# A change to a kernel

A Trainium2 kernel in Tile for eight cores. Each change is traced through the code before it is run; then its result is given, and at the end why.

## The inputs

From the reference program:

~~~python
kernel_name = 'mk_cond_resid_d4_seqx_r4_20ee24'
~~~

The reference program's inputs, by name, type and shape, before any split over the cores:

~~~text
x: bfloat16 [4, 512, 512]
cond_2048: bfloat16 [4, 512]
L0_cond_W_emb: bfloat16 [512, 1024]
L0_cond_b_emb: bfloat16 [1024]
L0_cond_g_norm: bfloat16 [512]
L0_cond_W_qkv: bfloat16 [512, 1536]
L0_cond_g_q: bfloat16 [32]
L0_cond_g_k: bfloat16 [32]
L0_cond_W_out: bfloat16 [512, 512]
L1_cond_W_ih: bfloat16 [512, 1536]
L1_cond_W_hh: bfloat16 [512, 1536]
L1_cond_b_ih: bfloat16 [1536]
L1_cond_b_hh: bfloat16 [1536]
L3_cond_b: bfloat16 [512]
~~~

## The kernel

This version passes the check below. Parts that the changes do not touch are left out, as marked.

~~~python
import math
import concourse.bass as bass
from concourse import libnrt, mybir
from concourse.libnrt import PhysicalAddress
from concourse.masks import make_identity
import concourse.replica_groups as rgs
BF = mybir.dt.bfloat16
F32 = mybir.dt.float32
AF = mybir.ActivationFunctionType
OP = mybir.AluOpType
ET = mybir.EngineType
GROUPS = [list(range(8))]
NIT = 6
MAX_STEP2 = 0.01
REC_LO, REC_HI = 1e-30, 1e25
def input_shard_spec():
    return {}
def _bits(mask):
    return bin(mask).count("1")
def slow_path(nc, tc, ins, out, cp, pp, v):
    ident, epsx, vT, gqk, bsum, diag, hsel, hselT = (v[n] for n in ("ident", "epsx", "vT", "gqk", "bsum", "diag", "hsel", "hselT"))
    wemb, wqkv, wout, wih, whh, brow = (v[n] for n in ("wemb", "wqkv", "wout", "wih", "whh", "brow"))
    vr = nc.values_load(v["oki"][:], min_val=0, max_val=128)
    with tc.If(vr < 128, label="slow"):
        with tc.sbuf_pool(name="slow", bufs=1) as sp:
            def psum(shape, dt, name):
                return pp.tile(shape, dt, name=name, tag="pk", bufs=3)
            x = ins["x"]
            xr = v["xr"]
            xs = v["xs"]
            st = sp.tile([128, 8], F32, name="s_st")
            h = sp.tile([128, 4], F32, name="s_h")
            hb = sp.tile([128, 4], BF, name="s_hb")
            s8 = sp.tile([128, 8], F32, name="s_s8")
            xn = v["xnT"]
            kqt = v["qx"][:].rearrange("p m a t -> p (m a t)").rearrange("p (c m t) -> p c m t", c=2, m=4)
            sq = sp.tile([128, 512], BF, name="s_sq")
            rr = v["lnr"][:, 0:512]
            rb = v["rkq"][:, 0:512]
            vv = v["kh"]
            pr = sp.tile([128, 512], BF, name="s_pr")
            pt = sp.tile([128, 512], BF, name="s_pt")
            sm = sp.tile([128, 2], F32, name="s_sm")
            oo = v["kraw"]
            oT = v["ev"][1][:].rearrange("p r d -> p (r d)").rearrange("p (m t) -> p m t", m=4)
            x1 = v["ev"][2][:].rearrange("p r d -> p (r d)").rearrange("p (m t) -> p m t", m=4)
            gi = sp.tile([128, 12, 512], BF, name="s_gi")
            g1 = sp.tile([128, 12], F32, name="s_g1")
            hh = v["xs"]
            x2 = v["vS"][:].rearrange("p a h e -> p (a h e)")[:, 0:2072].rearrange("p (m t) -> p m t", m=4)
            ob = sq
            nc.vector.memset(x2, 0.0)
            with tc.For_i(0, 4, 1) as b:
                nc.sync.dma_start(xr[:], x[bass.ds(b, 1)].rearrange("o (i p) d -> p (o i) d", p=128))
                nc.vector.tensor_copy(h[:], vT[:, bass.ds(b * 4, 4)])
                nc.vector.tensor_copy(hb[:], h[:])
                pe = psum([128, 8], F32, "s_pe")
                for m in range(8):
                    for k in range(4):
                        nc.tensor.matmul(pe[:, m:m + 1], wemb[:, k, m * 128:(m + 1) * 128], hb[:, k:k + 1], start=(k == 0), stop=(k == 3))
                nc.vector.tensor_tensor(s8[:], pe[:], vT[:, 16:24], OP.add)
                nc.vector.scalar_tensor_tensor(s8[:, 0:4], s8[:, 0:4], 1.0, vT[:, 24:28], OP.add, OP.mult)
                for i in range(4):
                    nc.scalar.activation(sq[:], xr[:, i, :], AF.Square, accum_out=st[:, i:i + 1])
                nc.scalar.activation(st[:, 4:8], st[:, 0:4], AF.Ln, bias=epsx[:], scale=1.0 / 512)
                nc.scalar.activation(st[:, 4:8], st[:, 4:8], AF.Exp, scale=-0.5)
                for i in range(4):
                    nc.vector.tensor_scalar(xs[:, i, :], xr[:, i, :], st[:, 4 + i:5 + i], None, OP.mult)
                for m in range(4):
                    p = psum([128, 512], BF, "s_p")
# ... lines 71 to 73 left out
                for c in range(2):
                    acc = pp.tile([16, 512], F32, name="s_acc", tag="po", bufs=1)
# ... lines 76 to 128 left out
                for c in range(12):
                    p = psum([128, 512], F32, "s_p")
                    for k in range(4):
                        nc.tensor.matmul(p[:], wih[:, k, c * 128:(c + 1) * 128], x1[:, k, :], start=(k == 0), stop=(k == 3))
                    nc.vector.tensor_scalar(gi[:, c, :], p[:], bsum[:, c:c + 1], None, OP.add)
                with tc.For_i(0, 512, 1) as t:
                    p = psum([128, 12], F32, "s_p")
                    for c in range(12):
                        for k in range(4):
                            nc.tensor.matmul(p[:, c:c + 1], whh[:, k, c * 128:(c + 1) * 128], hb[:, k:k + 1], start=(k == 0), stop=(k == 3))
                    gt = gi[:, :, bass.ds(t, 1)].rearrange("p c o -> p (c o)")
                    nc.vector.tensor_tensor(g1[:, 0:8], p[:, 0:8], gt[:, 0:8], OP.add)
                    nc.vector.tensor_tensor(g1[:, 8:12], p[:, 8:12], vT[:, 48:52], OP.add)
                    nc.scalar.activation(g1[:, 0:8], g1[:, 0:8], AF.Sigmoid)
                    nc.vector.tensor_tensor(g1[:, 8:12], g1[:, 8:12], g1[:, 0:4], OP.mult)
                    nc.vector.tensor_tensor(g1[:, 8:12], g1[:, 8:12], gt[:, 8:12], OP.add)
                    nc.scalar.activation(g1[:, 8:12], g1[:, 8:12], AF.Tanh)
                    nc.vector.tensor_tensor(h[:], h[:], g1[:, 8:12], OP.subtract)
                    nc.vector.tensor_tensor(h[:], h[:], g1[:, 4:8], OP.mult)
                    nc.vector.tensor_tensor(h[:], h[:], g1[:, 8:12], OP.add)
                    nc.vector.tensor_copy(hb[:], h[:])
                    nc.vector.tensor_copy(hh[:, :, bass.ds(t, 1)].rearrange("p c o -> p (c o)"), h[:])
                nc.vector.tensor_tensor(x2[:, :, 6:518], hh[:], x1, OP.add)
                with tc.For_i(0, 4, 1) as i:
                    p = psum([128, 512], F32, "s_p")
                    for m in range(4):
                        for j in range(7):
                            nc.tensor.matmul(p[:, m * 128:(m + 1) * 128], x2[:, m, bass.ds(i * 128 + j, 128)], diag[:, j, m, :], start=(j == 0), stop=(j == 6))
                    nc.vector.tensor_tensor(ob[:], p[:], brow[:], OP.add)
                    nc.sync.dma_start(out[bass.ds(b, 1), bass.ds(i * 128, 128), :].rearrange("o p d -> p (o d)"), ob[:])
def kernel(tc, ins, outs):
    nc = tc.nc
    out = outs[0]
    x = ins["x"]
    pid = nc.partition_id()
    b = pid // 2
    half = pid % 2
    with tc.sbuf_pool(name="const", bufs=1) as cp, tc.sbuf_pool(name="work", bufs=2) as wk, \
            tc.psum_pool(name="psum", bufs=1) as pp, \
            tc.manual_schedule(engines={ET.PE, ET.Activation, ET.DVE, ET.Pool, ET.SP}):
        def bank(shape, dt, tag, name):
            return pp.tile(shape, dt, name=name, tag=tag, bufs={"ps": 4, "po": 1, "pk": 3}[tag])
        wemb = cp.tile([128, 4, 1024], BF, name="wemb")
        we_src = ins["L0_cond_W_emb"].rearrange("(k p) n -> p k n", p=128)
        nc.sync.dma_start(wemb[:, 0:2, :], we_src[:, 0:2, :])
        xr = cp.tile([128, 4, 512], BF, name="xr")
        nc.sync.dma_start(xr[:, 0:2, :], x[bass.ds(b, 1), bass.ds(half * 256, 256), :].rearrange("o (i p) d -> p (o i) d", p=128))
        nc.sync.dma_start(xr[:, 2:4, :], x[bass.ds(b, 1), bass.ds(256 - half * 256, 256), :].rearrange("o (i p) d -> p (o i) d", p=128))
        vrow = cp.tile([54, 128], BF, name="vrow")
        nc.scalar.dma_start(vrow[0:16, :], ins["cond_2048"].rearrange("b (k p) -> (b k) p", p=128))
        nc.scalar.dma_start(vrow[16:24, :], ins["L0_cond_b_emb"].rearrange("(k p) -> k p", p=128))
        nc.scalar.dma_start(vrow[24:28, :], ins["L0_cond_g_norm"].rearrange("(k p) -> k p", p=128))
        nc.scalar.dma_start(vrow[28:40, :], ins["L1_cond_b_ih"].rearrange("(k p) -> k p", p=128))
        nc.gpsimd.dma_start(vrow[40:52, :], ins["L1_cond_b_hh"].rearrange("(k p) -> k p", p=128))
        nc.gpsimd.dma_start(vrow[52:53, :].rearrange("o (a d) -> o a d", a=4), ins["L0_cond_g_q"][:].unsqueeze(0).unsqueeze(0).to_broadcast([1, 4, 32]))
        nc.gpsimd.dma_start(vrow[53:54, :].rearrange("o (a d) -> o a d", a=4), ins["L0_cond_g_k"][:].unsqueeze(0).unsqueeze(0).to_broadcast([1, 4, 32]))
        nc.sync.dma_start(wemb[:, 2:4, :], we_src[:, 2:4, :])
        wqkv = cp.tile([128, 4, 1536], BF, name="wqkv")
        wq_src = ins["L0_cond_W_qkv"].rearrange("(k p) n -> p k n", p=128)
        for s in (1, 0, 2):
            nc.sync.dma_start(wqkv[:, :, s * 512:(s + 1) * 512], wq_src[:, :, s * 512:(s + 1) * 512])
        wout = cp.tile([128, 4, 512], BF, name="wout")
        nc.sync.dma_start(wout[:], ins["L0_cond_W_out"].rearrange("(k p) n -> p k n", p=128))
        wih = cp.tile([128, 4, 1536], BF, name="wih")
        nc.sync.dma_start(wih[:], ins["L1_cond_W_ih"].rearrange("(k p) n -> p k n", p=128))
        whh = cp.tile([128, 4, 1536], BF, name="whh")
        nc.sync.dma_start(whh[:], ins["L1_cond_W_hh"].rearrange("(k p) n -> p k n", p=128))
        brow = cp.tile([128, 512], BF, name="brow")
        nc.sync.dma_start(brow[:], ins["L3_cond_b"][:].unsqueeze(0).to_broadcast([128, 512]))
        epsx = cp.tile([128, 1], F32, name="epsx")
        nc.vector.memset(epsx[:], 1e-6)
        warm = cp.tile([128, 1], F32, name="warm")
        nc.scalar.activation(warm[:], epsx[:], AF.Abs_reciprocal_sqrt)
        ident = cp.tile([128, 128], BF, name="ident")
        make_identity(nc, ident[:])
        hsel = cp.tile([128, 4, 16], BF, name="hsel")
        nc.vector.memset(hsel[:], 0.0)
        for m in range(4):
            for a in range(4):
                nc.vector.memset(hsel[a * 32:a * 32 + 32, m, 4 * m + a:4 * m + a + 1], 1.0)
        hselT = cp.tile([16, 4, 128], BF, name="hselT")
        onec = cp.tile([128, 1], BF, name="onec")
        nc.vector.memset(onec[:], 1.0)
        sel = cp.tile([128, 2], F32, name="sel")
        nc.vector.memset(sel[:, 0:1], 1.0)
        nc.vector.memset(sel[:, 1:2], 0.0)
        ev = [cp.tile([128, 8, 256], BF, name=f"ev{i}") for i in range(4)] + [cp.tile([6, 8, 256], BF, name=f"eve{i}") for i in range(2)] + [cp.tile([1, 8, 6], BF, name="evf")]
        qx = cp.tile([128, 4, 4, 256], BF, name="qx")
        x2 = [cp.tile([128, 2, 268], BF, name=f"x2_{hb}") for hb in range(2)]
        bhnb = cp.tile([128, 4, 128], BF, name="bhnb")
        nc.vector.memset(qx[:].rearrange("p a b c -> p (a b c)"), 0.0)
        vS = cp.tile([128, 4, 16, 33], BF, name="vS")
        nc.gpsimd.memset(vS[:, :, :, 32:33], 1.0)
        vT = cp.tile([128, 54], F32, name="vT")
        embT = cp.tile([128, 4], BF, name="embT")
        h0 = cp.tile([128, 4], F32, name="h0")
        h0m = cp.tile([128, 4], F32, name="h0m")
        m0 = cp.tile([128, 1], F32, name="m0")
        m1 = cp.tile([128, 1], F32, name="m1")
        sc = cp.tile([128, 4], F32, name="sc")
        sh = cp.tile([128, 4], F32, name="sh")
        gqk = cp.tile([128, 1], F32, name="gqk")
        bsum = cp.tile([128, 12], F32, name="bsum")
        xnT = cp.tile([128, 4, 512], BF, name="xnT")
        oR = cp.tile([128, 2, 512], BF, name="oR")
        oT = cp.tile([128, 4, 256], BF, name="oT")
        x1T = cp.tile([128, 4, 256], BF, name="x1T")
        ssq = cp.tile([128, 4], F32, name="ssq")
        rstd = cp.tile([128, 4], F32, name="rstd")
        xs = cp.tile([128, 4, 512], BF, name="xs")
        pw = bank([128, 128], F32, "pk", "pw")
        def keep_warm(n):
            for _ in range(n):
                nc.tensor.matmul(pw[:], ident[:], ident[:], start=True, stop=True)
        keep_warm(18)
        pv = bank([128, 54], BF, "po", "pv")
        nc.tensor.transpose(pv[:], vrow[:], ident[0:54, 0:54])
        for i in range(4):
            junk = wk.tile([128, 512], BF, name="junk")
            if i % 2:
                nc.scalar.activation(junk[:], xr[:, i, :], AF.Square, accum_out=ssq[:, i:i + 1])
            else:
                nc.vector.scalar_tensor_tensor(junk[:], xr[:, i, :], 1.0, xr[:, i, :], OP.mult, OP.mult, accum_out=ssq[:, i:i + 1])
        nc.scalar.activation(rstd[:], ssq[:], AF.Abs_reciprocal_sqrt, bias=epsx[:], scale=1.0 / 512)
        nc.vector.tensor_copy(vT[:], pv[:])
        nc.vector.tensor_copy(h0[:], vT[:, bass.ds(b * 4, 4)])
        nc.vector.tensor_copy(embT[:], h0[:])
        for i in range(4):
            nc.vector.tensor_scalar(xs[:, i, :], xr[:, i, :], rstd[:, i:i + 1], None, OP.mult)
        pts = [bank([128, 512], BF, "ps", f"pt{m}") for m in range(4)]
        keep_warm(20)
        for i in range(4):
            for m in range(4):
                nc.tensor.transpose(pts[m][:, i * 128:(i + 1) * 128], xs[:, i, m * 128:(m + 1) * 128], ident[:])
        pe_ = bank([128, 8], F32, "pk", "pe_")
        for m in range(8):
            for k in range(4):
                nc.tensor.matmul(pe_[:, m:m + 1], wemb[:, k, m * 128:(m + 1) * 128], embT[:, k:k + 1], start=(k == 0), stop=(k == 3))
        keep_warm(8)
        nc.vector.tensor_copy(m0[:], sel[:, bass.ds(half, 1)])
        nc.vector.tensor_scalar(m1[:], m0[:], -1.0, 1.0, OP.mult, OP.add)
        nc.vector.tensor_scalar(gqk[:], vT[:, 52:53], vT[:, 53:54], 1.0 / math.sqrt(32.0), OP.mult, OP.mult)
        nc.vector.tensor_scalar(h0m[:], h0[:], m0[:], None, OP.mult)
        nc.vector.tensor_tensor(bsum[:, 0:8], vT[:, 28:36], vT[:, 40:48], OP.add)
        nc.vector.tensor_copy(bsum[:, 8:12], vT[:, 36:40])
        ss8 = cp.tile([128, 8], F32, name="ss8")
        nc.vector.tensor_tensor(ss8[:], pe_[:], vT[:, 16:24], OP.add)
        nc.vector.scalar_tensor_tensor(sc[:], ss8[:, 0:4], 1.0, vT[:, 24:28], OP.add, OP.mult)
        nc.vector.tensor_copy(sh[:], ss8[:, 4:8])
        for m in range(4):
            if m % 2:
                nc.scalar.activation(xnT[:, m, :], pts[m][:], AF.Identity, scale=sc[:, m:m + 1], bias=sh[:, m:m + 1])
            else:
                nc.vector.tensor_scalar(xnT[:, m, :], pts[m][:], sc[:, m:m + 1], sh[:, m:m + 1], OP.mult, OP.add)
        kh = cp.tile([128, 4, 512], BF, name="kh")
        kraw = cp.tile([128, 4, 512], BF, name="kraw")
        qraw = cp.tile([128, 4, 256], BF, name="qraw")
        lnr = cp.tile([16, 768], F32, name="lnr")
        rkq = cp.tile([16, 768], BF, name="rkq")
        pT_ = bank([16, 4, 128], BF, "po", "pT_")
        for m in range(4):
            nc.tensor.transpose(pT_[:, m, :], hsel[:, m, :], ident[:])
        nc.vector.tensor_copy(hselT[:], pT_[:])
        ssk = bank([16, 512], F32, "ps", "ssk")
        ssq_ = bank([16, 256], F32, "ps", "ssq_")
        pend = []
        for m in range(4):
            for raw, n, col, acc in ((kraw, 512, 512, ssk), (qraw, 256, 0, ssq_)):
                pk = bank([128, 512], F32, "pk", "pk")
                for k in range(4):
                    nc.tensor.matmul(pk[:, 0:n], wqkv[:, k, col + m * 128:col + (m + 1) * 128], xnT[:, k, 0:n], start=(k == 0), stop=(k == 3))
                sq = wk.tile([128, n], BF, name=f"sq{n}")
                nc.scalar.activation(sq[:], pk[:, 0:n], AF.Square)
                nc.vector.tensor_copy(raw[:, m, :], pk[:, 0:n])
                pend.append((acc, m, sq))
                if len(pend) > 2:
                    acc_, m_, sq_ = pend.pop(0)
                    nc.tensor.matmul(acc_[:], hsel[:, m_, :], sq_[:], start=(m_ == 0), stop=(m_ == 3))
        def vp(i):
            pvv = bank([128, 512], F32, "pk", "pvv")
            for k in range(4):
                nc.tensor.matmul(pvv[:], xnT[:, k, i * 128:(i + 1) * 128], wqkv[:, k, 1024:1536], start=(k == 0), stop=(k == 3))
            nc.vector.tensor_copy(vS[:, i, :, 0:32], pvv[:].rearrange("p (h d) -> p h d", d=32))
        vp(0)
        for acc_, m_, sq_ in pend:
            nc.tensor.matmul(acc_[:], hsel[:, m_, :], sq_[:], start=(m_ == 0), stop=(m_ == 3))
        nc.scalar.activation(rkq[:, 0:512], ssk[:], AF.Abs_reciprocal_sqrt, bias=epsx[0:16], scale=1.0 / 32)
        nc.scalar.activation(rkq[:, 512:768], ssq_[:], AF.Abs_reciprocal_sqrt, bias=epsx[0:16], scale=1.0 / 32)
        nc.scalar.activation(warm[:], epsx[:], AF.Exp)
        vp(1)
        def nrm(m):
            pb = bank([128, 512], F32, "pk", "pb")
            nc.tensor.matmul(pb[:], hselT[:, m, :], rkq[:, 0:512], start=True, stop=True)
            nc.vector.tensor_tensor(kh[:, m, :], kraw[:, m, :], pb[:], OP.mult)
            pb2 = bank([128, 256], F32, "pk", "pb2")
            nc.tensor.matmul(pb2[:], hselT[:, m, :], rkq[:, 512:768], start=True, stop=True)
            qh = wk.tile([128, 256], BF, name="qh")
            nc.vector.scalar_tensor_tensor(qh[:], qraw[:, m, :], gqk[:], pb2[:], OP.mult, OP.mult)
            for a in range(4):
                nc.vector.tensor_copy(qx[a * 32:a * 32 + 32, m, a, :], qh[a * 32:a * 32 + 32, :])
        pTs = {}
        def scores(p, hf):
            m = p // 2
            for kk in (2 * hf, 2 * hf + 1):
                ps = bank([128, 2, 256], F32, "ps", "ps")
                nc.tensor.matmul(ps[:], kh[:, m, kk * 128:(kk + 1) * 128], qx[:, m, 2 * (p % 2):2 * (p % 2) + 2, :], start=True, stop=True)
                pTs[p, kk] = wk.tile([128, 2, 256], BF, name="pT", bufs=12)
                nc.scalar.activation(pTs[p, kk][:], ps[:], AF.Exp)
        po = {}
        recs = cp.tile([128, 4, 2, 4, 1], F32, name="recs")
        def pvm(p):
            m = p // 2
            if p % 2 == 0:
                po[m] = bank([128, 2, 4, 33], F32, "po", "po")
            for h in (2 * p, 2 * p + 1):
                for q in range(2):
                    for kt in range(4):
                        nc.tensor.matmul(po[m][:, q, h % 4, :], pTs[p, kt][:, h % 2, q * 128:(q + 1) * 128], vS[:, kt, h, :], start=(kt == 0), stop=(kt == 3))
            if p % 2 == 1:
                rec = recs[:, m]
                nc.vector.reciprocal(rec, po[m][:, :, :, 32:33])
                for q in range(2):
                    nc.vector.tensor_tensor(oR[:, q, m * 128:(m + 1) * 128].rearrange("p (h d) -> p h d", d=32), po[m][:, q, :, 0:32], rec[:, q].to_broadcast([128, 4, 32]), OP.mult)
        def otr(m):
            pt = bank([128, 256], BF, "pk", "pto")
            for q in range(2):
                nc.tensor.transpose(pt[:, q * 128:(q + 1) * 128], oR[:, q, m * 128:(m + 1) * 128], ident[:])
            nc.vector.tensor_copy(oT[:, m, :], pt[:])
        p1s = []
        def p1mm(m, lhsT, rhs, cs=slice(0, 256), start=False, stop=False):
            nc.tensor.matmul(p1s[m // 2][:, m % 2, cs], lhsT, rhs, start=start, stop=stop)
        def p1x():
            for i in range(2):
                p1s.append(bank([128, 2, 256], F32, "pk", f"p1_{i}"))
            for m in range(4):
                for q in range(2):
                    p1mm(m, xr[:, q, m * 128:(m + 1) * 128], ident[:], slice(q * 128, (q + 1) * 128), start=(m % 2 == 0 and q == 0))
        def p1k(k):
            for m in range(4):
                p1mm(m, wout[:, k, m * 128:(m + 1) * 128], oT[:, k, :], stop=(k == 3 and m == 1))
                if m == k:
                    p1mm(m, ident[:], oT[:, k, :], stop=(k == 3))
        nrm(0)
        fill = {0: [lambda: vp(2)], 1: [lambda: vp(3), lambda: nrm(1)], 3: [lambda: nrm(2)], 5: [lambda: nrm(3)], 7: [p1x], 8: [lambda: otr(0)], 10: [lambda: p1k(0)],
                12: [lambda: otr(1)], 14: [lambda: p1k(1)], 16: [lambda: otr(2)]}
        for p in range(8):
            fill.setdefault(2 * p + 3, []).append(lambda p=p: pvm(p))
        fill[17].append(lambda: p1k(2))
        for n in range(18):
            if n < 16:
                scores(n // 2, n % 2)
            for f in fill.get(n, ()):
                f()
        otr(3)
        p1k(3)
        nc.scalar.activation(x1T[:, 0:2, :], p1s[0][:], AF.Identity)
        nc.vector.tensor_copy(x1T[:, 2, :], p1s[1][:, 0, :])
        nc.scalar.activation(x1T[:, 3, :], p1s[1][:, 1, :], AF.Identity)
        for m in range(4):
            nc.gpsimd.tensor_copy(bhnb[:, m, :], vT[:, 48 + m:49 + m].to_broadcast([128, 128]))
        gi = [[cp.tile([128, 2, 256], BF, name=f"gi{g}_{hb}") for hb in range(2)] for g in range(3)]
        bhn = vT[:, 48:52]
        H = [[cp.tile([128, 2, 257], BF, name=f"H{hb}{i}") for i in range(2)] for hb in range(2)]
        cin = cp.tile([128, 2 * NIT, 2], F32, name="cin")
        NX = 2 * (NIT - 1)
        recv = [cp.tile([128, 2], BF, name=f"recv{i}") for i in range(NX)]
        send = [cp.tile([128, 2], BF, name=f"send{i}") for i in range(NX)]
        for t in recv:
            nc.gpsimd.memset(t[:], 0.0)
        oS = [cp.tile([128, 256], BF, name=f"oS{i}") for i in range(4)] + [cp.tile([6, 256], BF, name=f"oSe{i}") for i in range(2)] + [cp.tile([1, 6], BF, name="oSf")]
        diag = cp.tile([128, 7, 4, 128], BF, name="diag")
        u = cp.tile([128, 4, 4], F32, name="u")
        vt = cp.tile([128, 7, 4], F32, name="vt")
        tmp4 = cp.tile([128, 4], F32, name="tmp4")
# ... lines 403 to 423 left out
        with tc.collective(replica_groups=GROUPS, shared_outs=[r[:] for r in recv] + [e[:] for e in ev], sems=NX + 8) as cc:
            def exchange(i, src):
                for arm in tc.SwitchCoreId([ET.Pool], n=256):
                    peer = rgs.get_hbm_peer(arm.pa)
                    if arm.logical % 2 == 0:
                        cc.remote_dma(recv[i][:], src, remote_sem=cc.sems[i], pid=peer.peer_pid, routing_id=peer.peer_routing_id, dma_engine_mask=peer.peer_dma_mask)
                    else:
                        cc.wait_inc(cc.sems[i], _bits(peer.peer_dma_mask), acquire=[recv[i][:]])
            NP = 2 * NIT
            RN, Z = {}, {}
            def traj(p):
                return H[p % 2][(p // 2) % 2]
            def mm(dst, lhsT, rhs, start=False):
                nc.tensor.matmul(dst, lhsT, rhs, start=start, stop=True, skip_group_check=True)
            def acc_rn(p, g, src, j):
                hb, k = p % 2, 2 * (src % 2) + j
                for c in range(4):
                    c0 = (c // 2) * 1024 + (2 * hb + c % 2) * 128
                    mm(RN[hb, g][:, c, :], whh[:, k, c0:c0 + 128], traj(src)[:, j, g * 128:g * 128 + 128])
            def acc_z(p, g, src):
                hb = p % 2
                for j in range(2):
                    k = 2 * (src % 2) + j
                    for jo in range(2):
                        c0 = 512 + (2 * hb + jo) * 128
                        mm(Z[hb][:, g, jo, :], whh[:, k, c0:c0 + 128], traj(src)[:, j, g * 128:g * 128 + 128])
            def own_id(p, g, parts=(0, 1)):
                hb = p % 2
                cs = slice(g * 128, (g + 1) * 128)
                if p < 4:
                    RN[hb, g] = bank([128, 4, 128], F32, "ps", "rn")
                    if g == 0:
                        Z[hb] = bank([128, 2, 2, 128], F32, "pk", "zz")
                if 0 in parts:
                    mm(RN[hb, g][:, 0:2, :], ident[:], gi[0][hb][:, :, cs], start=True)
                    mm(RN[hb, g][:, 2:4, :], ident[:], bhnb[:, 2 * hb:2 * hb + 2, :])
                if 1 in parts:
                    mm(Z[hb][:, g], ident[:], gi[1][hb][:, :, cs], start=(g == 0))
            def own_acc(p, g, parts=(0, 1)):
                if 0 in parts:
                    for j in range(2):
                        acc_rn(p, g, p - 2, j)
                if 1 in parts:
                    acc_z(p, g, p - 2)
            def own(p, g):
                for part in range(2):
                    own_id(p, g, (part,))
                    own_acc(p, g, (part,))
            pgs, r0, hn0, zc0, z0, nn0 = ({} for _ in range(6))
            def gate_mm(gate, hb, tag):
                pg = pgs[gate, hb] = bank([128, 2, 256], F32, tag, "pg")
                for j in range(2):
                    c = gate * 4 + 2 * hb + j
                    for k in range(4):
                        nc.tensor.matmul(pg[:, j, :], wih[:, k, c * 128:(c + 1) * 128], x1T[:, k, :], start=(k == 0), stop=(k == 3))
            def gate_ev(gate, hb, act):
                for j in range(2):
                    c = gate * 4 + 2 * hb + j
                    if act:
                        nc.scalar.activation(gi[gate][hb][:, j, :], pgs[gate, hb][:, j, :], AF.Identity, bias=bsum[:, c:c + 1])
                    else:
                        nc.vector.tensor_scalar(gi[gate][hb][:, j, :], pgs[gate, hb][:, j, :], bsum[:, c:c + 1], None, OP.add)
            def r_0(hb):
                r0[hb] = wk.tile([128, 2, 256], BF, name="r0")
                nc.scalar.activation(r0[hb][:], gi[0][hb][:], AF.Sigmoid)
            def hn_0(hb, src):
                hn0[hb] = wk.tile([128, 2, 256], BF, name="hn0")
                for j in range(2):
                    nc.vector.scalar_tensor_tensor(hn0[hb][:, j, :], r0[hb][:, j, :], bhn[:, 2 * hb + j:2 * hb + j + 1], src[:, j, :], OP.mult, OP.add)
            def z_0(hb):
                zc0[hb] = wk.tile([128, 2, 256], BF, name="zc0")
                z0[hb] = wk.tile([128, 2, 256], F32, name="z0")
                nc.scalar.activation(zc0[hb][:], gi[1][hb][:], AF.Sigmoid, scale=-1.0)
                nc.scalar.activation(z0[hb][:], gi[1][hb][:], AF.Sigmoid)
            def nn_0(hb, bias):
                nn0[hb] = wk.tile([128, 2, 256], BF, name="nn0")
                if bias:
                    for j in range(2):
                        c = 8 + 2 * hb + j
                        nc.scalar.activation(nn0[hb][:, j, :], hn0[hb][:, j, :], AF.Tanh, bias=bsum[:, c:c + 1])
                else:
                    nc.scalar.activation(nn0[hb][:], hn0[hb][:], AF.Tanh)
            def scan_0(hb):
                nc.gpsimd.tensor_copy(H[hb][0][:, :, 0], h0m[:, 2 * hb:2 * hb + 2])
                bb = wk.tile([128, 2, 256], BF, name="bb0")
                for j in range(2):
                    nc.vector.tensor_tensor(bb[:, j, :], zc0[hb][:, j, :], nn0[hb][:, j, :], OP.mult)
                    nc.vector.tensor_tensor_scan(H[hb][0][:, j, 1:257], z0[hb][:, j, :], bb[:, j, :], h0m[:, 2 * hb + j:2 * hb + j + 1], OP.mult, OP.add)
            st = {}
            def ew_a(p, g):
                pr, pz, pn = RN[p % 2, g][:, 0:2, :], Z[p % 2][:, g], RN[p % 2, g][:, 2:4, :]
                r = wk.tile([128, 2, 128], BF, name="r", bufs=3)
                z = wk.tile([128, 2, 128], F32, name="z", bufs=3)
                zc = wk.tile([128, 2, 128], BF, name="zc", bufs=3)
                hn = wk.tile([128, 2, 128], BF, name="hn", bufs=3)
                nn = wk.tile([128, 2, 128], BF, name="nn", bufs=3)
# ... lines 520 to 526 left out
            def ew_b(p, g):
                z, zc, nn = st[p, g]
                bb = wk.tile([128, 2, 128], BF, name="bb", bufs=3)
                nc.vector.tensor_tensor(bb[:], zc[:], nn[:], OP.mult)
                st[p, g] = (z, bb)
            def ew_s(p, g, j):
                z, bb = st[p, g]
                D = traj(p)
                init = cin[:, p, j:j + 1] if g == 0 else D[:, j, 128:129]
                nc.vector.tensor_tensor_scan(D[:, j, 1 + g * 128:129 + g * 128], z[:, j, :], bb[:, j, :], init, OP.mult, OP.add)
            def carry_in(p):
                hb = p % 2
                nc.gpsimd.tensor_scalar(cin[:, p, :], recv[p - 2][:], m1[:], None, OP.mult)
                nc.gpsimd.tensor_tensor(cin[:, p, :], cin[:, p, :], h0m[:, 2 * hb:2 * hb + 2], OP.add)
                if p < NP - 1:
                    nc.gpsimd.tensor_copy(traj(p)[:, :, 0], cin[:, p, :])
            def carry_out(p):
                nc.gpsimd.tensor_copy(send[p][:], traj(p)[:, :, 256])
                exchange(p, send[p][:])
            def resid(hb, lo, eng, js=slice(0, 2)):
                eng.tensor_tensor(x2[hb][:, js, 6 + lo:134 + lo], traj(NP - 2 + hb)[:, js, 1 + lo:129 + lo], x1T[:, 2 * hb + js.start:2 * hb + js.stop, lo:lo + 128], OP.add)
            def conv_mm(pc, hb, i, jm, first, last):
                for j in range(7):
                    nc.tensor.matmul(pc, x2[hb][:, jm, i * 128 + j:i * 128 + j + 128], diag[:, j, 2 * hb + jm, :], start=(first and j == 0), stop=(last and j == 6))
            pcs = {}
            def conv(hb, i, tag):
                pc = pcs[hb, i] = bank([128, 256], F32, tag, "pc")
                nc.tensor.matmul(pc[:], ident[:], brow[:, hb * 256:hb * 256 + 256], start=True, stop=False)
                for jm in range(2):
                    conv_mm(pc[:, jm * 128:jm * 128 + 128], hb, i, jm, False, jm == 1)
            def conv_ev(hb, i):
                nc.scalar.activation(oS[2 * hb + i][:], pcs[hb, i][:], AF.Identity)
            def edge_mm(hb, tag):
                pf = pcs[hb, 2] = bank([6, 256], F32, tag, "pf")
                for jm in range(2):
                    for j in range(6):
                        nc.tensor.matmul(pf[:, jm * 128:(jm + 1) * 128], x2[hb][:, jm, 256 + j:262 + j], diag[:, j, 2 * hb + jm, :], start=(jm == 0 and j == 0), stop=(jm == 1 and j == 5))
            def edge_ev(hb):
                nc.scalar.activation(oS[4 + hb][:], pcs[hb, 2][:], AF.Identity)
            es = [kraw[0:6, 2 * hb:2 * hb + 2, :].rearrange("p a (c d) -> p (a c) d", c=2) for hb in range(2)]
            def edge_sum(hb):
                nc.vector.tensor_tensor(es[hb], ev[2 * hb][0:6, :, :].rearrange("p (b h) d -> h p b d", h=2)[1], ev[4 + hb][:].rearrange("p (b h) d -> h p b d", h=2)[0], OP.add)
            def edge_store(hb):
                nc.sync.dma_start(ov[0, 1, 0:6, :, hb * 256:hb * 256 + 256], es[hb], cond=(pid == 0))
            vmax = cp.tile([128, 6], F32, name="vmax")
            vok = cp.tile([128, 6], BF, name="vok")
            dh = {}
            def guard(hb, g):
                d = dh[hb, g] = wk.tile([128, 2, 128], BF, name="dh", bufs=4)
                cs = slice(1 + g * 128, 129 + g * 128)
                nc.vector.tensor_tensor(d[:], traj(NP - 2 + hb)[:, :, cs], traj(NP - 4 + hb)[:, :, cs], OP.subtract)
            def guard_sq(hb, g):
                d = dh[hb, g]
                nc.scalar.activation(d[:], d[:], AF.Square, accum_out=vmax[:, 2 * hb + g:2 * hb + g + 1])
            def guard_softmax():
                ra = recs[:].rearrange("p a b c d -> p (a b c d)")
                nc.vector.tensor_reduce(vmax[:, 4:5], ra, mybir.AxisListType.X, OP.max)
                nc.vector.tensor_reduce(vmax[:, 5:6], ra, mybir.AxisListType.X, OP.min)
                nc.vector.tensor_scalar(vok[:, 4:5], vmax[:, 4:5], REC_HI, None, OP.is_le)
                nc.vector.tensor_scalar(vok[:, 5:6], vmax[:, 5:6], REC_LO, None, OP.is_ge)
            def verdict():
                nc.vector.tensor_scalar(vok[:, 0:4], vmax[:, 0:4], MAX_STEP2, None, OP.is_le)
                pf = bank([1, 6], F32, "po", "pf")
                nc.tensor.matmul(pf[:], onec[:], vok[:], start=True, stop=True)
                nc.vector.tensor_copy(oS[6][:], pf[:])
            def gather(*cs):
                for arm in tc.SwitchCoreId([ET.Pool], n=256):
                    r = arm.logical % 8
                    dst = libnrt.logical_to_physical_core_id(arm.logical - r, arm.node_id_4)
                    pa = PhysicalAddress.from_phys(dst, node_id=arm.node_id_4)
                    mask = libnrt.get_dma_mask_from_physical(arm.pa.phys, dst)
                    tot = sum(_bits(libnrt.get_dma_mask_from_physical(libnrt.logical_to_physical_core_id(arm.logical - r + rr, arm.node_id_4), dst)) for rr in range(8))
                    for c in cs:
                        sem = cc.sems[NX + c]
                        cc.remote_dma(ev[c][:, r, :], oS[c][:], remote_sem=sem, pid=pa.pnc, routing_id=pa.rid, dma_engine_mask=mask, local_sem=cc.sems[NX + 7])
                        if r == 0:
                            cc.wait_inc(sem, tot, acquire=[ev[c][:]])
                    if cs[-1] == 5:
                        cc.wait_inc(cc.sems[NX + 7], 7 * _bits(mask), acquire_for_writing=[o[:] for o in oS], block_collective=True)
            ov = out.rearrange("b (h i p) d -> i h p b d", p=128, i=2)
            def store(c):
                hb, i = c // 2, c % 2
                for h in range(2):
                    lo = 6 if (h, i) == (1, 0) else 0
                    nc.sync.dma_start(ov[i, h, lo:128, :, hb * 256:hb * 256 + 256], ev[c][:].rearrange("p (b h) d -> h p b d", h=2)[h, lo:128], cond=(pid == 0))
            gate_mm(0, 0, "ps")
            gate_mm(2, 0, "ps")
            gate_mm(1, 0, "ps")
            gate_mm(0, 1, "ps")
            gate_mm(1, 1, "pk")
            gate_mm(2, 1, "pk")
            gate_ev(0, 0, False)
            r_0(0)
# ... lines 620 to 650 left out
            def finish(p, g):
                ew_s(p, g, 1)
                if p + 1 < NP:
                    acc_rn(p + 1, g, p, 1)
                    acc_z(p + 1, g, p)
                if p + 2 < NP:
                    own(p + 2, g)
                if g == 1 and p < NX:
                    carry_out(p)
# ... lines 660 to 717 left out
            okf = cp.tile([1, 1], F32, name="okf")
            oki = cp.tile([1, 1], mybir.dt.int32, name="oki")
# ... lines 720 to 725 left out
~~~

## The check

Each version is built for the chip and then run in the instruction-level simulator with its race detector on. The run must end, and the outputs must be finite and agree with the reference within bounds. A version can fail by a data race, a semaphore race, a deadlock, NaN or inf, wrong values, a read of memory that it has not written, or a refusal by the build. The simulator fills memory that was never written with NaN and refuses most reads of bytes that still belong to an earlier tile. Tile gives a tile its slot at its first write; tiles of one tag take their slots in the order in which the code first writes them, while other ready work may be reordered; a deadlock over slots is found when the kernel is built.

## Change 1, to the kernel above

~~~diff
--- before.py
+++ after.py
@@ -37,7 +37,7 @@
             sq = sp.tile([128, 512], BF, name="s_sq")
             rr = v["lnr"][:, 0:512]
             rb = v["rkq"][:, 0:512]
-            vv = v["kh"]
+            vv = v["ev"][4][:].rearrange("p r d -> p (r d)").rearrange("p (i n) -> p i n", i=4)
             pr = sp.tile([128, 512], BF, name="s_pr")
             pt = sp.tile([128, 512], BF, name="s_pt")
             sm = sp.tile([128, 2], F32, name="s_sm")
@@ -47,9 +47,10 @@
             gi = sp.tile([128, 12, 512], BF, name="s_gi")
             g1 = sp.tile([128, 12], F32, name="s_g1")
             hh = v["xs"]
-            x2 = v["vS"][:].rearrange("p a h e -> p (a h e)")[:, 0:2072].rearrange("p (m t) -> p m t", m=4)
+            x2 = [v["ev"][c][:].rearrange("p r d -> p (r d)")[:, 0:1036].rearrange("p (m t) -> p m t", m=2) for c in (0, 3)]
             ob = sq
-            nc.vector.memset(x2, 0.0)
+            for t in x2:
+                nc.vector.memset(t, 0.0)
             with tc.For_i(0, 4, 1) as b:
                 nc.sync.dma_start(xr[:], x[bass.ds(b, 1)].rearrange("o (i p) d -> p (o i) d", p=128))
                 nc.vector.tensor_copy(h[:], vT[:, bass.ds(b * 4, 4)])
@@ -148,12 +149,13 @@
                     nc.vector.tensor_tensor(h[:], h[:], g1[:, 8:12], OP.add)
                     nc.vector.tensor_copy(hb[:], h[:])
                     nc.vector.tensor_copy(hh[:, :, bass.ds(t, 1)].rearrange("p c o -> p (c o)"), h[:])
-                nc.vector.tensor_tensor(x2[:, :, 6:518], hh[:], x1, OP.add)
+                for m in range(2):
+                    nc.vector.tensor_tensor(x2[m][:, :, 6:518], hh[:, 2 * m:2 * m + 2, :], x1[:, 2 * m:2 * m + 2, :], OP.add)
                 with tc.For_i(0, 4, 1) as i:
                     p = psum([128, 512], F32, "s_p")
                     for m in range(4):
                         for j in range(7):
-                            nc.tensor.matmul(p[:, m * 128:(m + 1) * 128], x2[:, m, bass.ds(i * 128 + j, 128)], diag[:, j, m, :], start=(j == 0), stop=(j == 6))
+                            nc.tensor.matmul(p[:, m * 128:(m + 1) * 128], x2[m // 2][:, m % 2, bass.ds(i * 128 + j, 128)], diag[:, j, m, :], start=(j == 0), stop=(j == 6))
                     nc.vector.tensor_tensor(ob[:], p[:], brow[:], OP.add)
                     nc.sync.dma_start(out[bass.ds(b, 1), bass.ds(i * 128, 128), :].rearrange("o p d -> p (o d)"), ob[:])
 def kernel(tc, ins, outs):
@@ -173,7 +175,6 @@
         nc.sync.dma_start(wemb[:, 0:2, :], we_src[:, 0:2, :])
         xr = cp.tile([128, 4, 512], BF, name="xr")
         nc.sync.dma_start(xr[:, 0:2, :], x[bass.ds(b, 1), bass.ds(half * 256, 256), :].rearrange("o (i p) d -> p (o i) d", p=128))
-        nc.sync.dma_start(xr[:, 2:4, :], x[bass.ds(b, 1), bass.ds(256 - half * 256, 256), :].rearrange("o (i p) d -> p (o i) d", p=128))
         vrow = cp.tile([54, 128], BF, name="vrow")
         nc.scalar.dma_start(vrow[0:16, :], ins["cond_2048"].rearrange("b (k p) -> (b k) p", p=128))
         nc.scalar.dma_start(vrow[16:24, :], ins["L0_cond_b_emb"].rearrange("(k p) -> k p", p=128))
@@ -212,13 +213,16 @@
         sel = cp.tile([128, 2], F32, name="sel")
         nc.vector.memset(sel[:, 0:1], 1.0)
         nc.vector.memset(sel[:, 1:2], 0.0)
-        ev = [cp.tile([128, 8, 256], BF, name=f"ev{i}") for i in range(4)] + [cp.tile([6, 8, 256], BF, name=f"eve{i}") for i in range(2)] + [cp.tile([1, 8, 6], BF, name="evf")]
+        ev = [cp.tile([128, 8, 256], BF, name=f"ev{i}") for i in range(4)] + [cp.tile([128, 8, 256], BF, name="eve0"), cp.tile([6, 8, 256], BF, name="eve1")] + [cp.tile([1, 8, 6], BF, name="evf")]
         qx = cp.tile([128, 4, 4, 256], BF, name="qx")
         x2 = [cp.tile([128, 2, 268], BF, name=f"x2_{hb}") for hb in range(2)]
         bhnb = cp.tile([128, 4, 128], BF, name="bhnb")
         nc.vector.memset(qx[:].rearrange("p a b c -> p (a b c)"), 0.0)
-        vS = cp.tile([128, 4, 16, 33], BF, name="vS")
-        nc.gpsimd.memset(vS[:, :, :, 32:33], 1.0)
+        vS = [cp.tile([128, 2, 16, 33], BF, name=f"vS{i}") for i in range(2)]
+        nc.gpsimd.memset(vS[0][:, :, :, 32:33], 1.0)
+        kh = [cp.tile([128, 4, 256], BF, name=f"kh{i}") for i in range(2)]
+        for t in (kh[1], vS[1]):
+            nc.gpsimd.memset(t[:], 0.0)
         vT = cp.tile([128, 54], F32, name="vT")
         embT = cp.tile([128, 4], BF, name="embT")
         h0 = cp.tile([128, 4], F32, name="h0")
@@ -243,21 +247,21 @@
         keep_warm(18)
         pv = bank([128, 54], BF, "po", "pv")
         nc.tensor.transpose(pv[:], vrow[:], ident[0:54, 0:54])
-        for i in range(4):
+        for i in range(2):
             junk = wk.tile([128, 512], BF, name="junk")
             if i % 2:
                 nc.scalar.activation(junk[:], xr[:, i, :], AF.Square, accum_out=ssq[:, i:i + 1])
             else:
                 nc.vector.scalar_tensor_tensor(junk[:], xr[:, i, :], 1.0, xr[:, i, :], OP.mult, OP.mult, accum_out=ssq[:, i:i + 1])
-        nc.scalar.activation(rstd[:], ssq[:], AF.Abs_reciprocal_sqrt, bias=epsx[:], scale=1.0 / 512)
+        nc.scalar.activation(rstd[:, 0:2], ssq[:, 0:2], AF.Abs_reciprocal_sqrt, bias=epsx[:], scale=1.0 / 512)
         nc.vector.tensor_copy(vT[:], pv[:])
         nc.vector.tensor_copy(h0[:], vT[:, bass.ds(b * 4, 4)])
         nc.vector.tensor_copy(embT[:], h0[:])
-        for i in range(4):
+        for i in range(2):
             nc.vector.tensor_scalar(xs[:, i, :], xr[:, i, :], rstd[:, i:i + 1], None, OP.mult)
-        pts = [bank([128, 512], BF, "ps", f"pt{m}") for m in range(4)]
+        pts = [bank([128, 256], BF, "ps", f"pt{m}") for m in range(4)]
         keep_warm(20)
-        for i in range(4):
+        for i in range(2):
             for m in range(4):
                 nc.tensor.transpose(pts[m][:, i * 128:(i + 1) * 128], xs[:, i, m * 128:(m + 1) * 128], ident[:])
         pe_ = bank([128, 8], F32, "pk", "pe_")
@@ -277,61 +281,82 @@
         nc.vector.tensor_copy(sh[:], ss8[:, 4:8])
         for m in range(4):
             if m % 2:
-                nc.scalar.activation(xnT[:, m, :], pts[m][:], AF.Identity, scale=sc[:, m:m + 1], bias=sh[:, m:m + 1])
+                nc.scalar.activation(xnT[:, m, 0:256], pts[m][:], AF.Identity, scale=sc[:, m:m + 1], bias=sh[:, m:m + 1])
             else:
-                nc.vector.tensor_scalar(xnT[:, m, :], pts[m][:], sc[:, m:m + 1], sh[:, m:m + 1], OP.mult, OP.add)
-        kh = cp.tile([128, 4, 512], BF, name="kh")
+                nc.vector.tensor_scalar(xnT[:, m, 0:256], pts[m][:], sc[:, m:m + 1], sh[:, m:m + 1], OP.mult, OP.add)
         kraw = cp.tile([128, 4, 512], BF, name="kraw")
-        qraw = cp.tile([128, 4, 256], BF, name="qraw")
         lnr = cp.tile([16, 768], F32, name="lnr")
         rkq = cp.tile([16, 768], BF, name="rkq")
         pT_ = bank([16, 4, 128], BF, "po", "pT_")
         for m in range(4):
             nc.tensor.transpose(pT_[:, m, :], hsel[:, m, :], ident[:])
         nc.vector.tensor_copy(hselT[:], pT_[:])
-        ssk = bank([16, 512], F32, "ps", "ssk")
-        ssq_ = bank([16, 256], F32, "ps", "ssq_")
-        pend = []
+        ss = bank([16, 512], F32, "ps", "ss")
+        sqs = {}
+        def head_sums(m):
+            nc.tensor.matmul(ss[:], hsel[:, m, :], sqs[m][:], start=(m == 0), stop=(m == 3))
         for m in range(4):
-            for raw, n, col, acc in ((kraw, 512, 512, ssk), (qraw, 256, 0, ssq_)):
-                pk = bank([128, 512], F32, "pk", "pk")
+            pk = bank([128, 512], F32, "pk", "pk")
+            for part, col in ((0, 512), (1, 0)):
                 for k in range(4):
-                    nc.tensor.matmul(pk[:, 0:n], wqkv[:, k, col + m * 128:col + (m + 1) * 128], xnT[:, k, 0:n], start=(k == 0), stop=(k == 3))
-                sq = wk.tile([128, n], BF, name=f"sq{n}")
-                nc.scalar.activation(sq[:], pk[:, 0:n], AF.Square)
-                nc.vector.tensor_copy(raw[:, m, :], pk[:, 0:n])
-                pend.append((acc, m, sq))
-                if len(pend) > 2:
-                    acc_, m_, sq_ = pend.pop(0)
-                    nc.tensor.matmul(acc_[:], hsel[:, m_, :], sq_[:], start=(m_ == 0), stop=(m_ == 3))
-        def vp(i):
-            pvv = bank([128, 512], F32, "pk", "pvv")
+                    nc.tensor.matmul(pk[:, part * 256:part * 256 + 256], wqkv[:, k, col + m * 128:col + (m + 1) * 128], xnT[:, k, 0:256], start=(k == 0), stop=(k == 3))
+            sqs[m] = wk.tile([128, 512], BF, name="sq512")
+            nc.scalar.activation(sqs[m][:], pk[:], AF.Square)
+            nc.vector.tensor_copy(kraw[:, m, :], pk[:])
+            if m:
+                head_sums(m - 1)
+        pvv = {}
+        def vp_mm(i):
+            pvv[i] = bank([128, 512], F32, "pk", "pvv")
             for k in range(4):
-                nc.tensor.matmul(pvv[:], xnT[:, k, i * 128:(i + 1) * 128], wqkv[:, k, 1024:1536], start=(k == 0), stop=(k == 3))
-            nc.vector.tensor_copy(vS[:, i, :, 0:32], pvv[:].rearrange("p (h d) -> p h d", d=32))
-        vp(0)
-        for acc_, m_, sq_ in pend:
-            nc.tensor.matmul(acc_[:], hsel[:, m_, :], sq_[:], start=(m_ == 0), stop=(m_ == 3))
-        nc.scalar.activation(rkq[:, 0:512], ssk[:], AF.Abs_reciprocal_sqrt, bias=epsx[0:16], scale=1.0 / 32)
-        nc.scalar.activation(rkq[:, 512:768], ssq_[:], AF.Abs_reciprocal_sqrt, bias=epsx[0:16], scale=1.0 / 32)
+                nc.tensor.matmul(pvv[i][:], xnT[:, k, i * 128:(i + 1) * 128], wqkv[:, k, 1024:1536], start=(k == 0), stop=(k == 3))
+        def vp_ev(i):
+            nc.vector.tensor_copy(vS[0][:, i, :, 0:32], pvv[i][:].rearrange("p (h d) -> p h d", d=32))
+        pair = tc.collective(replica_groups=GROUPS, shared_outs=[kh[1][:], vS[1][:]], sems=2, stream="pair")
+        cp_ = pair.__enter__()
+        def swap(bufs, sem):
+            for arm in tc.SwitchCoreId([ET.Pool], n=256):
+                peer = rgs.get_hbm_peer(arm.pa)
+                cp_.remote_dma(bufs[1][:], bufs[0][:], remote_sem=sem, pid=peer.peer_pid, routing_id=peer.peer_routing_id, dma_engine_mask=peer.peer_dma_mask)
+                cp_.wait_inc(sem, _bits(peer.peer_dma_mask), acquire=[bufs[1][:]])
+        vp_mm(0)
+        vp_ev(0)
+        head_sums(3)
+        nc.scalar.activation(rkq[:, 0:512], ss[:], AF.Abs_reciprocal_sqrt, bias=epsx[0:16], scale=1.0 / 32)
         nc.scalar.activation(warm[:], epsx[:], AF.Exp)
-        vp(1)
-        def nrm(m):
-            pb = bank([128, 512], F32, "pk", "pb")
-            nc.tensor.matmul(pb[:], hselT[:, m, :], rkq[:, 0:512], start=True, stop=True)
-            nc.vector.tensor_tensor(kh[:, m, :], kraw[:, m, :], pb[:], OP.mult)
-            pb2 = bank([128, 256], F32, "pk", "pb2")
-            nc.tensor.matmul(pb2[:], hselT[:, m, :], rkq[:, 512:768], start=True, stop=True)
-            qh = wk.tile([128, 256], BF, name="qh")
-            nc.vector.scalar_tensor_tensor(qh[:], qraw[:, m, :], gqk[:], pb2[:], OP.mult, OP.mult)
-            for a in range(4):
-                nc.vector.tensor_copy(qx[a * 32:a * 32 + 32, m, a, :], qh[a * 32:a * 32 + 32, :])
+        vp_mm(1)
+        pbs, qh = {}, {}
+        for m in range(4):
+            pbs[m] = bank([128, 512], F32, ("ps", "ps", "pk", "po")[m], "pb")
+            nc.tensor.matmul(pbs[m][:], hselT[:, m, :], rkq[:, 0:512], start=True, stop=True)
+        def khat(m):
+            nc.vector.tensor_tensor(kh[0][:, m, :], kraw[:, m, 0:256], pbs[m][:, 0:256], OP.mult)
+        def qhat(m):
+            qh[m] = wk.tile([128, 256], BF, name="qh", bufs=3)
+            nc.vector.scalar_tensor_tensor(qh[m][:], kraw[:, m, 256:512], gqk[:], pbs[m][:, 256:512], OP.mult, OP.mult)
+        def qblk(m, *heads):
+            for a in heads:
+                nc.vector.tensor_copy(qx[a * 32:a * 32 + 32, m, a, :], qh[m][a * 32:a * 32 + 32, :])
+        khat(0)
+        qhat(0)
+        qblk(0, 0, 1)
+        for m in range(1, 4):
+            khat(m)
+        swap(kh, cp_.sems[0])
+        qblk(0, 2, 3)
+        qhat(1)
+        qblk(1, 0, 1, 2, 3)
+        vp_ev(1)
+        swap(vS, cp_.sems[1])
+        qhat(2)
+        qhat(3)
+        pair.__exit__(None, None, None)
         pTs = {}
         def scores(p, hf):
             m = p // 2
             for kk in (2 * hf, 2 * hf + 1):
                 ps = bank([128, 2, 256], F32, "ps", "ps")
-                nc.tensor.matmul(ps[:], kh[:, m, kk * 128:(kk + 1) * 128], qx[:, m, 2 * (p % 2):2 * (p % 2) + 2, :], start=True, stop=True)
+                nc.tensor.matmul(ps[:], kh[hf][:, m, (kk % 2) * 128:(kk % 2 + 1) * 128], qx[:, m, 2 * (p % 2):2 * (p % 2) + 2, :], start=True, stop=True)
                 pTs[p, kk] = wk.tile([128, 2, 256], BF, name="pT", bufs=12)
                 nc.scalar.activation(pTs[p, kk][:], ps[:], AF.Exp)
         po = {}
@@ -343,7 +368,7 @@
             for h in (2 * p, 2 * p + 1):
                 for q in range(2):
                     for kt in range(4):
-                        nc.tensor.matmul(po[m][:, q, h % 4, :], pTs[p, kt][:, h % 2, q * 128:(q + 1) * 128], vS[:, kt, h, :], start=(kt == 0), stop=(kt == 3))
+                        nc.tensor.matmul(po[m][:, q, h % 4, :], pTs[p, kt][:, h % 2, q * 128:(q + 1) * 128], vS[kt // 2][:, kt % 2, h, :], start=(kt == 0), stop=(kt == 3))
             if p % 2 == 1:
                 rec = recs[:, m]
                 nc.vector.reciprocal(rec, po[m][:, :, :, 32:33])
@@ -368,15 +393,13 @@
                 p1mm(m, wout[:, k, m * 128:(m + 1) * 128], oT[:, k, :], stop=(k == 3 and m == 1))
                 if m == k:
                     p1mm(m, ident[:], oT[:, k, :], stop=(k == 3))
-        nrm(0)
-        fill = {0: [lambda: vp(2)], 1: [lambda: vp(3), lambda: nrm(1)], 3: [lambda: nrm(2)], 5: [lambda: nrm(3)], 7: [p1x], 8: [lambda: otr(0)], 10: [lambda: p1k(0)],
-                12: [lambda: otr(1)], 14: [lambda: p1k(1)], 16: [lambda: otr(2)]}
-        for p in range(8):
-            fill.setdefault(2 * p + 3, []).append(lambda p=p: pvm(p))
-        fill[17].append(lambda: p1k(2))
+        fill = {4: [lambda: qblk(2, 0, 1, 2, 3)], 6: [lambda: pvm(0), lambda: qblk(3, 0, 1, 2, 3)], 7: [lambda: pvm(1)], 8: [lambda: pvm(2), p1x],
+                9: [lambda: pvm(3), lambda: otr(0)], 10: [lambda: p1k(0)], 11: [lambda: pvm(4), lambda: otr(1)], 12: [lambda: p1k(1)],
+                13: [lambda: pvm(5)], 15: [lambda: pvm(6), lambda: otr(2)], 17: [lambda: pvm(7), lambda: p1k(2)]}
+        order = [(p, 0) for p in range(4)] + [(p, 1) for p in range(4)] + [(p, hf) for p in range(4, 8) for hf in range(2)]
         for n in range(18):
             if n < 16:
-                scores(n // 2, n % 2)
+                scores(*order[n])
             for f in fill.get(n, ()):
                 f()
         otr(3)
@@ -565,7 +588,7 @@
                 nc.scalar.activation(oS[4 + hb][:], pcs[hb, 2][:], AF.Identity)
             es = [kraw[0:6, 2 * hb:2 * hb + 2, :].rearrange("p a (c d) -> p (a c) d", c=2) for hb in range(2)]
             def edge_sum(hb):
-                nc.vector.tensor_tensor(es[hb], ev[2 * hb][0:6, :, :].rearrange("p (b h) d -> h p b d", h=2)[1], ev[4 + hb][:].rearrange("p (b h) d -> h p b d", h=2)[0], OP.add)
+                nc.vector.tensor_tensor(es[hb], ev[2 * hb][0:6, :, :].rearrange("p (b h) d -> h p b d", h=2)[1], ev[4 + hb][0:6].rearrange("p (b h) d -> h p b d", h=2)[0], OP.add)
             def edge_store(hb):
                 nc.sync.dma_start(ov[0, 1, 0:6, :, hb * 256:hb * 256 + 256], es[hb], cond=(pid == 0))
             vmax = cp.tile([128, 6], F32, name="vmax")
@@ -598,7 +621,7 @@
                     tot = sum(_bits(libnrt.get_dma_mask_from_physical(libnrt.logical_to_physical_core_id(arm.logical - r + rr, arm.node_id_4), dst)) for rr in range(8))
                     for c in cs:
                         sem = cc.sems[NX + c]
-                        cc.remote_dma(ev[c][:, r, :], oS[c][:], remote_sem=sem, pid=pa.pnc, routing_id=pa.rid, dma_engine_mask=mask, local_sem=cc.sems[NX + 7])
+                        cc.remote_dma((ev[c][0:6] if c == 4 else ev[c])[:, r, :], oS[c][:], remote_sem=sem, pid=pa.pnc, routing_id=pa.rid, dma_engine_mask=mask, local_sem=cc.sems[NX + 7])
                         if r == 0:
                             cc.wait_inc(sem, tot, acquire=[ev[c][:]])
                     if cs[-1] == 5:
~~~

### Trace

1. Hunks in order.
 - slow_path: `vv` moves from `kh` to an `ev[4]` view; `x2` becomes two `ev[0]`/`ev[3]` views, with memset, add and matmul indices following.
 - Loads: the `xr[:, 2:4]` DMA goes.
 - Tiles: `ev[4]` grows to 128 partitions; `vS` and `kh` become pairs; `kh[1]` and `vS[1]` are zeroed on Pool.
 - Norm: loops shrink to i = 0, 1; `pts` [128, 256]; `xnT` 0:256.
 - Projection: `qraw`, `ssk`, `ssq_` go; `ss`, `sqs`, `pvv`, `pbs`, `qh` (bufs=3) come; tags ps, pk, po.
 - Collective "pair": 2 semaphores, `swap` on Pool.
 - scores/pvm: half index; new `fill` and `order`.
 - edge_sum and gather: `ev[4][0:6]`.

2. Missing rows: does the fast path still read `xr[:, 2:4]`, `ssq[:, 2:4]` or `xnT[:, :, 256:512]`? The rstd activation reads `ssq[:, 0:2]`; `xs` is scaled for i = 0, 1; transposes fill `pts[m]` columns 0:256, its whole width. Projections read `xnT[:, k, 0:256]`, and `vp_mm` runs for i = 0 and 1, reaching column 255. `p1x` reads `xr` with q in 0, 1. slow_path reloads all of `xr` per b before squaring. Closed by those index ranges.

3. Projection bank. For each m, `pk` holds K in 0:256 and Q in 256:512, each a group with `start=(k == 0)`. Does Q's start spoil K? K's four matmuls are finished by then; the Trainium skill's PSUM page says a first matmul clears bits over the bank, not data. K's data stays. `sqs[m]` covers 512 columns, and `head_sums(m)` accumulates one 512-column group in `ss`, m = 0 starting, m = 3 stopping. `rkq[:, 0:512]` is therefore [k | q], and `pbs[m]` repeats that split. `khat` uses 0:256 and `qhat` 256:512 of both `kraw` and `pbs`. Each DVE operation has one tensor input from PSUM, and its output is SBUF.

4. `sq512` has 2 slots. `sqs[2]` needs `head_sums(0)`, emitted in trip m = 1; `sqs[3]` needs `head_sums(1)`, emitted in trip 2. `head_sums(3)` comes after `vp_mm(0)`, before `rkq`. No wait points forward.

5. PSUM slots.
 - ps (4): pts0..3, ss, pbs0, pbs1, then score tiles. `ss` takes a slot freed by an `xnT` evacuation; pbs0 and pbs1 take the next two. Their last readers, `qhat(0)` and `qhat(1)`, precede the score loop.
 - pk (3): pw, pe_, pk×4, pvv0, pvv1, pbs2, then p1_0, p1_1, pto. The second `pk` tile needs pw, last written by `keep_warm(8)` earlier on PE. pbs2 needs the last `pk`, read by Square and the `kraw` copy. p1_0 and p1_1 replace the pvv tiles, both evacuated; the first pto replaces pbs2, read by `khat(2)` and `qhat(2)`. Later pto tiles reuse the third slot.
 - po (1): pv, pT_, pbs3, po[0]. pbs3 waits for the `hselT` copy, which its matmul also needs. po[0] waits for `qhat(3)`, emitted before the loop.
 No cycle appears.

6. `pT`, 12 slots, is tighter. Order n = 0..3 is (0..3, 0), n = 4..7 is (0..3, 1). Tiles 0-7 are first halves; n = 4 and 5 fill 8-11. At n = 6, `scores(2, 1)` writes tiles 12 and 13, needing 0 and 1, whose readers are in `pvm(0)`, emitted after these scores. Does it lock? The writer is the ACT Exp; `pvm(0)` is on PE. PE's own score matmuls need only ps tiles 8 and 9, freed by n = 4 Exps. PE then reaches `pvm(0)`, whose inputs come from n = 0 and n = 4. It runs and releases ACT.
 At n = 7, tiles 14, 15 need `pvm(0)` too, which also reads tiles 8 and 9, and PE needs ps tiles 10, 11 from n = 5. At n = 8, PE needs ps 12, 13, hence the n = 6 Exps, hence `pvm(0)`, already earlier on PE. At n = 9 the same chain again uses `pvm(0)`. n = 10 needs slots released by `pvm(2)` at n = 8. n = 15 needs 18, 19, released by `pvm(4)` at n = 11. Every chain runs backward on PE, so it ends.

7. Other loop order. `pvm(4)` at 11 follows p4's second half at 9; `pvm(7)` at 17 follows n = 15. `otr(0)` at 9 follows `pvm(1)` at 7, `otr(1)` at 11 follows `pvm(3)` at 9, and `otr(2)` at 15 follows `pvm(5)` at 13. `p1x` at 8 precedes `p1k(0)` at 10. `qblk(2)` at 4 precedes p = 4 at n = 8; `qblk(3)` at 6 precedes p = 6 at n = 12. `qh` has 3 slots; `qh[3]` reuses `qh[0]`, whose last reader `qblk(0, 2, 3)` is already emitted.

8. Swap contents. `b = pid // 2`, so an HBM pair holds one batch, each core the other's 256 rows. Keys are own then peer on both cores, and `kh[hf]` matches `vS[kt // 2]` row for row; softmax sums do not depend on key order. The transfer carries the whole of `vS[0]`, so column 32's ones arrive too. `kh[0]` is complete after `khat(3)`; `vS[0]` after `vp_ev(1)`, both before their swap.

9. Swap ordering. Does either side wait before sending? The arm calls `remote_dma` and then `wait_inc` on both cores, so each send precedes its wait, and kh precedes vS on both. `sems[0]` and `sems[1]` each get one sender. The count uses the receiver's own peer mask while the sender uses its own; `exchange` relies on equal bit counts from even to odd, and the reverse direction is new. Nothing printed makes them unequal. PE's reads of `kh[1]` and `vS[1]` follow the acquire. The Pool zeroing of those tiles precedes `__enter__`, and both are declared in `shared_outs`, as the zeroed `recv` tiles are.

10. Sources have no `local_sem`. Could something overwrite `kh[0]` or `vS[0]` while being sent? The old `vv` and `x2` aliases named `kh` and `vS` in slow_path; those are exactly the aliases moved to `ev`. No printed later write touches either source. slow_path's middle and the construction of `v` are left out; the printed aliases no longer name `kh` or `vS`.

11. Moved aliases. `ev[4]` has 8·256 = 2048 elements = 4·512 on 128 partitions. `x2` views are 1036 = 2·518, and writes to 6:518 leave zeroed padding; the last conv read is 384 + 6 + 128 = 518. oT is `ev[1]` and x1 is `ev[2]`, so none overlap. Fast-path stores that read `ev[0]` or `ev[3]` become tracked write-after-read dependencies, as `ev[1]` already is.

12. Gather: `ev[4][0:6][:, r, :]` is [6, 256], matching `oS[4]`; edge_sum reads the same six partitions. The acquire spans 128 partitions, but partitions 6-127 are read only as slow_path's `vv`. Space shrinks: `qraw` and the `sq256` slots go, one qh slot comes, and `ev[4]` keeps 4096 bytes per partition.

13. Forecast: no fault follows from the printed lines. The riskiest access is the peer's write into `kh[1]`/`vS[1]`, closed by `shared_outs` and `wait_inc(..., acquire=[bufs[1][:]])`. Residual doubt lies in the second collective's stream and the missing local completion wait. A pass is expected.

Verdict before the run: it passes the check (chance of passing: 75 in 100).

### Result

The version passed the check.

## Why change 1 passed

A near version failed with a semaphore race:

~~~text
concourse.bass_interp.WorkerRaceCondition: Worker process crashed during simulation: 1 (exit code 1), 2 (exit code 1), 3 (exit code 1), 5 (exit code 1), 6 (exit code 1), 7 (exit code 1)
[cut]
~~~

From that version to this one:

~~~diff
--- before.py
+++ after.py
@@ -313,5 +313,5 @@
         def vp_ev(i):
             nc.vector.tensor_copy(vS[0][:, i, :, 0:32], pvv[i][:].rearrange("p (h d) -> p h d", d=32))
-        pair = tc.collective(replica_groups=GROUPS, shared_outs=[kh[1][:], vS[1][:]], sems=2)
+        pair = tc.collective(replica_groups=GROUPS, shared_outs=[kh[1][:], vS[1][:]], sems=2, stream="pair")
         cp_ = pair.__enter__()
         def swap(bufs, sem):
~~~

The likeliest place to break was the second collective. `pair` opens over `GROUPS`, with two `swap` transfers inside, and `cc` later opens over the same eight cores. The two have separate `sems` lists, but the near version below shows that this alone does not keep them apart. The argument that does is `stream="pair"`.

The near version differs only by lacking that argument, and it fails with `WorkerRaceCondition` in workers 1, 2, 3, 5, 6 and 7 in the printed part. The run decides the rule: here, with nothing else changed, the pair collective needs its own stream. Likely, without it, both collectives signal on one shared set of semaphores, so an increment belonging to one can land around a wait of the other with nothing ordering it after that wait or after the increments that the wait counted. The detector reports such an unordered remote increment whether it lands before or after the wait. The message names no semaphore or pair.

Inside the pair the printed code shows no fault in the data. Each receive buffer has one sender and its own semaphore, and `acquire=[bufs[1][:]]` makes this core's later reads of `kh[1]` and `vS[1]` wait, although `wait_inc` itself holds no engine. `kh[0]` and `vS[0]` have no printed later write, and slow_path's printed aliases moved to `ev`.

On a chip. No chip run of this version is shown, and a pass in the simulator leaves that open.

The trace in hindsight. The forecast was right. Step 9 closed the data transfer, with one sender per semaphore and the acquire on the receive buffer, and step 10 closed the sources as far as the printed lines go. The deciding argument was only left as doubt in step 13, "Residual doubt lies in the second collective's stream"; no step asked how `pair` and `cc` are kept apart, so the trace closed the risks inside the pair but not the one between the collectives. The pass settles both doubts of step 13 for the simulator: the stream argument suffices, and no local completion wait written in the kernel was required. Step 9's equal bit counts were a guess, and step 10 left the middle of slow_path and `v` open; the pass met no fault in either.

To carry over. When a change adds a second collective over the same cores, check that it is kept apart from the other one, here by its own `stream=`; separate `sems` and correct acquires did not suffice in the near version.
